# A change to a kernel

A Trainium2 kernel in raw Bass. Each change is traced through the code before it is run; then its result is given, and at the end why.

## The inputs

From the reference program:

~~~python
kernel_name = 'mk_metaformer_d1_conv_nchw512_r2_175e06'
~~~

The reference program's inputs, by name, type and shape:

~~~text
x: float32 [2, 256, 32, 32]
L0_conv_q_w1: float32 [128, 256]
L0_conv_q_g1: float32 [128]
L0_conv_q_b1: float32 [128]
L0_conv_q_w2: float32 [128, 128]
L0_conv_q_g2: float32 [128]
L0_conv_q_b2: float32 [128]
L0_conv_k_w1: float32 [128, 512]
L0_conv_k_g1: float32 [128]
L0_conv_k_b1: float32 [128]
L0_conv_k_w2: float32 [128, 128]
L0_conv_k_g2: float32 [128]
L0_conv_k_b2: float32 [128]
L0_conv_v_w: float32 [128, 512]
L0_conv_v_g: float32 [128]
L0_conv_v_b: float32 [128]
L0_conv_o_w: float32 [256, 128]
L0_conv_o_g: float32 [256]
L0_conv_o_b: float32 [256]
L0_ffn_Wg: float32 [256, 8]
L0_ffn_W1: float32 [8, 256, 1024]
L0_ffn_b1: float32 [8, 1024]
L0_ffn_W2: float32 [8, 1024, 256]
L0_ffn_b2: float32 [8, 256]
~~~

## The kernel

This version passes the check below. Parts that the changes do not touch are left out, as marked.

~~~python
from contextlib import ExitStack
import concourse.bass as bass
from concourse import mybir
F32 = mybir.dt.float32
F32R = mybir.dt.float32r
I32 = mybir.dt.int32
U32 = mybir.dt.uint32
ALU = mybir.AluOpType
ACT = mybir.ActivationFunctionType
AX = mybir.AxisListType
P = 128
B, C, N = 2, 256, 1024
TC = 128
KC = C // P
TOK = B * N
NBLK = TOK // P
UNIT = 512
UNITS = TOK // UNIT
BLKU = UNIT // P
E, H = 8, 1024
HJ = H // P
MBLK = TOK // P
LEAST = 4
BLOCKS = 2 * TOK // P + LEAST * E
TMAX = BLOCKS // 2
WIDE = 3
NQ = -(-(BLOCKS + E + MBLK) // WIDE) * WIDE
TILE = WIDE * P
HALF = NBLK // 2
ROW = C + E
RING = 4
WCOLS = KC * H + HJ * C
PIECE = WCOLS // HJ
SCALE = float(TC) ** -0.5
CHAN_EPS, TOK_EPS, GATE_EPS = 1e-6, 1e-5, 1e-6
def metaformer_kernel(nc, x_cn_d, x_tok_d, q1_d, q2_d, k1_d, k2_d, v_d, o_d, aff_d, og_d, ob_d,
                      wg_d, w1_d, b1_d, w2_d, b2_d, out_d):
    ctx = ExitStack()
    with ctx:
        def sb(name, shape, dt=F32, stack=ctx):
            return stack.enter_context(nc.sbuf_tensor(name, shape, dt))
        def sem(name):
            return ctx.enter_context(nc.semaphore(name))
        xs_d = nc.dram_tensor("xn_rows", (TOK, ROW), F32, kind="Internal").ap()
# ... lines 45 to 57 left out
        b1t = sb("b1t", [P, E * HJ])
        x1 = sb("x1", [P, NBLK, C])
        xn2 = sb("xn2", [P, NBLK, ROW])
        w_raw0 = sb("w_raw0", [P, WCOLS])
# ... lines 62 to 65 left out
        with ExitStack() as s:
            x_cn = sb("x_cn", [P, KC, TOK], stack=s)
            sq = [sb(f"sq{i}", [P, KC, UNIT], stack=s) for i in range(2)]
            std = sb("std", [P, UNITS, UNIT], stack=s)
# ... lines 70 to 80 left out
            og = sb("og", [P, C], stack=s)
            w_og = sb("w_og", [P, C], stack=s)
        with ExitStack() as s:
            pt_hi = [sb(f"pt_hi{i}", [P, N // P, UNIT], F32R, s) for i in range(2)]
            pt_lo = [sb(f"pt_lo{i}", [P, N // P, UNIT], F32R, s) for i in range(2)]
        s_w = ctx.enter_context(ExitStack())
        w_hi = [sb(f"w_hi{i}", [P, WCOLS], F32R, s_w) for i in range(2)]
        w_lo = [sb(f"w_lo{i}", [P, WCOLS], F32R, s_w) for i in range(2)]
        with ExitStack() as s:
            qk = [[sb(f"{n}{b}", [P, N], F32R, s) for n in ("q_hi", "q_lo", "k_hi", "k_lo")] for b in range(B)]
            vt = [[sb(f"{n}{b}", [P, N // P, TC], F32R, s) for n in ("vt_hi", "vt_lo")] for b in range(B)]
            prob = [sb(f"prob{i}", [P, N], stack=s) for i in range(2)]
        with ExitStack() as s:
            hot_r = sb("hot_r", [P, 2, HALF, P], F32R, s)
            hot_q = sb("hot_q", [P, 2, HALF, P], F32R, s)
        s_t = ctx.enter_context(ExitStack())
        h_raw = [sb(f"h_raw{i}", [P, TILE], stack=s_t) for i in range(RING)]
        h_hi = sb("h_hi", [P, HJ, TILE], F32R, s_t)
        h_lo = sb("h_lo", [P, HJ, TILE], F32R, s_t)
        x_hi = sb("x_hi", [P, KC, TILE], F32R, s_t)
        x_lo = sb("x_lo", [P, KC, TILE], F32R, s_t)
        b2b = sb("b2b", [P, E * C], stack=s_t)
        pad = sb("pad", [P, 4 * TOK + 2 * NBLK * TC + 2 * N - (RING + 2 * HJ + 2 * KC) * TILE - E * C], stack=s_t)
        score_next = sb("score_next", [P, WIDE, E])
        score = sb("score", [P, WIDE, E])
        s_y = ExitStack()
        with s_y:
            ctx_hi = sb("ctx_hi", [P, UNIT], F32R, s_y)
            ctx_lo = sb("ctx_lo", [P, UNIT], F32R, s_y)
            o_tmp = sb("o_tmp", [P, 2, C], stack=s_y)
            wo_hi = sb("wo_hi", [P, C], F32R, s_y)
            wo_lo = sb("wo_lo", [P, C], F32R, s_y)
            ob = sb("ob", [P, C], stack=s_y)
        s_y2 = ctx.enter_context(ExitStack())
        y_sum = sb("y_sum", [P, WIDE, C], stack=s_y2)
        y_out = sb("y_out", [P, WIDE, C], stack=s_y2)
        xg = sb("xg", [P, WIDE, ROW], stack=s_y2)
        gmax = sb("gmax", [P, B, KC])
        gsum = sb("gsum", [P, B, KC])
        gdot = sb("gdot", [P, B, KC])
        gvec = sb("gvec", [P, B, KC])
        kbias = sb("kbias", [P, B])
        vbias = sb("vbias", [P, B])
        rmax = sb("rmax", [P, NBLK])
        rneg = sb("rneg", [P, NBLK])
        rsum = sb("rsum", [P, NBLK])
        rinv = sb("rinv", [P, NBLK])
# ... lines 128 to 168 left out
        row_out = sb("row_out", [P, NQ], U32)
        idx_in = sb("idx_in", [P, WIDE], U32)
        idx_out = sb("idx_out", [P, WIDE], U32)
        banks = ctx.enter_context(nc.psum_tensor("banks", [P, 8, 512], F32))
        x_loaded = [sem(f"x_loaded{u}") for u in range(UNITS)]
        conv_loaded = sem("conv_loaded")
        xtok_loaded = sem("xtok_loaded")
        bias_loaded = sem("bias_loaded")
        w_loaded = [sem(f"w_loaded{i}") for i in range(2)]
        consts_made = sem("consts_made")
        pool_step = sem("pool_step")
        dve_step = sem("dve_step")
# ... lines 181 to 211 left out
        x1_ready = sem("x1_ready")
# ... lines 213 to 220 left out
        sel_ready = sem("sel_ready")
        rank_ready = sem("rank_ready")
        rank_taken = sem("rank_taken")
        hot_ready = sem("hot_ready")
        inv_ready = sem("inv_ready")
        inv_taken = sem("inv_taken")
        starts_ready = sem("starts_ready")
        table_step = sem("table_step")
        slots_ready = sem("slots_ready")
        xs_stored = sem("xs_stored")
        x1_stored = sem("x1_stored")
        x_gathered = sem("x_gathered")
        idx_in_set = sem("idx_in_set")
        idx_out_set = sem("idx_out_set")
        xg_turned = sem("xg_turned")
        xhi_done = sem("xhi_done")
        x_split = sem("x_split")
        l1_ready = sem("l1_ready")
        gelu_done = sem("gelu_done")
        h_hi_done = sem("h_hi_done")
        h_split = sem("h_split")
        l2_done = sem("l2_done")
        y_taken = sem("y_taken")
        y_ready = sem("y_ready")
        scores_kept = sem("scores_kept")
        score_moved = sem("score_moved")
        y_added = sem("y_added")
        y_free = sem("y_free")
        gathers_begun = sem("gathers_begun")
        adds_begun = sem("adds_begun")
        whi_done = sem("whi_done")
        w_split = sem("w_split")
        block = ctx.enter_context(nc.Block())
        PROJ = []
        for b in range(B):
            u, w = 2 * b, 2 * b + 1
            PROJ += [("q1", u), ("q1", w), ("q2", u), ("q2", w), ("k1", u), ("v", u), ("k1", w),
                     ("v", w), ("k2", u), ("k2", w)]
        AT = {item: n for n, item in enumerate(PROJ)}
        GROUPS = NBLK // BLKU
        XT_STEP = [4 * (i // 2) + 11 + i % 2 for i in range(NBLK // 2)]
        XT_BANK = [7] * 6 + [0, 1]
        STEPS = XT_STEP[-1] + 1
        LG_STEP, LG_BANK = (17, STEPS), (7, 2)
        RANK_STEP, RANK_BANK = (19, STEPS), (7, 3)
        INV_STEP, INV_BANK = (21, STEPS), (7, 4)
        def expert_range(eng, e):
            t0 = eng.value_load(starts[0:1, 0, e:e + 1], min_val=0, max_val=TMAX)
            t1 = eng.value_load(starts[0:1, 0, e + 1:e + 2], min_val=2, max_val=TMAX)
            odd0 = eng.value_load(starts[0:1, 1, e:e + 1], min_val=0, max_val=E)
            odd1 = eng.value_load(starts[0:1, 1, e + 1:e + 2], min_val=0, max_val=E)
            odd = eng.value_load(starts[0:1, 2, e:e + 1], min_val=0, max_val=1)
            return t0, t1, odd0, odd1, odd
        def load_expert(sp, e):
            raw = w_raw[e % 2]
            sp.dma_start(raw[:, 0:KC * H].rearrange("p (k h) -> p k h", k=KC),
                         w1_d[e].rearrange("(k p) h -> p k h", p=P)).then_inc(w_loaded[e % 2], 16)
            sp.dma_start(raw[:, KC * H:].rearrange("p (j d) -> p j d", j=HJ),
                         w2_d[e].rearrange("(j p) d -> p j d", p=P)).then_inc(w_loaded[e % 2], 16)
        @block.sync
        def _(sp):
            for u in range(UNITS):
                b, h = divmod(u, 2)
                sp.dma_start(x_cn[:, :, u * UNIT:(u + 1) * UNIT],
                             x_cn_d[b, :, h * UNIT:(h + 1) * UNIT].rearrange("(k p) n -> p k n", p=P)
                             ).then_inc(x_loaded[u], 16)
            for dst, src in ((w_q1, q1_d), (w_k1, k1_d), (w_v, v_d), (w_g, wg_d)):
                sp.dma_start(dst[:, :, :], src.rearrange("(k p) o -> p k o", p=P)).then_inc(conv_loaded, 16)
            for dst, src in ((w_q2, q2_d), (w_k2, k2_d), (w_o, o_d), (aff, aff_d),
                             (og, og_d.partition_broadcast(P)), (ob, ob_d.partition_broadcast(P))):
                sp.dma_start(dst[:, :], src).then_inc(conv_loaded, 16)
            sp.dma_start(x1[:, :, :], x_tok_d.rearrange("(i p) c -> p i c", p=P)).then_inc(xtok_loaded, 16)
            sp.dma_start(b1t[:, :], b1_d).then_inc(bias_loaded, 16)
            load_expert(sp, 0)
            sp.wait_ge(pv_ready, GROUPS)
            sp.dma_start(b2b[:, :], b2_d.partition_broadcast(P)).then_inc(bias_loaded, 16)
            def store_rows(half):
                sp.wait_ge(xn2_ready, HALF * (half + 1))
                sp.wait_ge(scores_ready, half + 1)
                sp.dma_start(xs_d[half * HALF * P:(half + 1) * HALF * P, :].rearrange("(i p) c -> p i c", p=P),
                             xn2[:, half * HALF:(half + 1) * HALF, :]).then_inc(xs_stored, 16)
            store_rows(0)
            sp.wait_ge(x1_ready, NBLK)
            sp.dma_start(out_d[0:TOK, :].rearrange("(i p) c -> p i c", p=P), x1[:, :, :]).then_inc(x1_stored, 16)
            sp.dma_start(out_d[TOK:TOK + TILE, :].rearrange("(i p) c -> p i c", p=P),
                         x1[:, 0:WIDE, :]).then_inc(x1_stored, 16)
            store_rows(1)
            sp.wait_ge(lg_ready, 2)
            load_expert(sp, 1)
            for e in range(2, E):
                sp.wait_ge(w_split, HJ * (e - 1))
                load_expert(sp, e)
        @block.gpsimd
        def _(pool):
            pool.memset(ident[:, :], 0.0).then_inc(pool_step, 1)
            pool.memset(below[:, :], -1.0).then_inc(pool_step, 1)
            pool.memset(avg[:, :], 1.0 / C).then_inc(consts_made, 1)
            pool.memset(ones[:, :], 1.0).then_inc(consts_made, 1)
            pool.memset(eps_c[:, :], CHAN_EPS).then_inc(consts_made, 1)
            pool.wait_ge(pool_step, 2)
            pool.affine_select(out=ident[:, :], in_=ident[:, :], compare_op=ALU.not_equal, fill=1.0, base=0,
                               pattern=[[-1, P]], channel_multiplier=1).then_inc(consts_made, 1)
            pool.affine_select(out=below[:, :], in_=below[:, :], compare_op=ALU.is_ge, fill=0.0, base=0,
                               pattern=[[-1, P]], channel_multiplier=1).then_inc(consts_made, 1)
            io = dict(allow_small_or_imprecise_dtypes=True)
            pool.iota(iota_r[:, :], [[1, P]], base=0, channel_multiplier=0, **io).then_inc(consts_made, 1)
            pool.iota(iota_e[:, :], [[1, E]], base=0, channel_multiplier=0, **io).then_inc(consts_made, 1)
            pool.iota(iota_blk[:, :, :], [[0, E], [P, MBLK]], base=0, channel_multiplier=0, **io
                      ).then_inc(consts_made, 1)
            pool.memset(seg[:, :, :], 1.0).then_inc(pool_step, 1)
            pool.wait_ge(pool_step, 3)
            pool.memset(seg[:, :, 0:1], 0.0).then_inc(consts_made, 1)
            pool.iota(run[0][:, :], [[TOK, E]], base=0, channel_multiplier=0, **io).then_inc(consts_made, 1)
            pool.memset(slot_id[:, :], 0.0).then_inc(consts_made, 1)
            pool.iota(token_id[:, :], [[P, NBLK]], base=1, channel_multiplier=1, **io).then_inc(consts_made, 1)
            pool.iota(spare_row[:, :].rearrange("p (a w) -> p a w", w=WIDE),
                      [[0, NQ // WIDE], [P, WIDE]], base=TOK + 1, channel_multiplier=1, **io).then_inc(consts_made, 1)
            pool.wait_ge(pv_ready, GROUPS)
            pool.wait_ge(w_loaded[0], 32)
            for k in range(HJ):
                c = slice(k * PIECE, (k + 1) * PIECE)
                pool.tensor_copy(w_hi[0][:, c], w_raw[0][:, c]).then_inc(whi_done, 1)
                pool.wait_ge(whi_done, k + 1)
                pool.tensor_tensor(w_lo[0][:, c], w_raw[0][:, c], w_hi[0][:, c].bitcast(F32),
                                   ALU.subtract).then_inc(w_split, 1)
            def gather(n, block):
                pool.tensor_copy(idx_in[:, :], row_in[:, bass.ds(block, WIDE)]).then_inc(idx_in_set, 1)
                pool.wait_ge(idx_in_set, n + 1)
                pool.sem_inc(gathers_begun, 1)
                for i in range(WIDE):
                    pool.indirect_dma_start(xg[:, i, :], None, xs_d,
                                            bass.IndirectOffsetOnAxis(ap=idx_in[:, i:i + 1], axis=0)
                                            ).then_inc(x_gathered, 16)
            pool.wait_ge(starts_ready, 1)
            pool.wait_ge(slots_ready, 1)
            pool.wait_ge(xs_stored, 32)
            gather(0, 0)
            pool.wait_ge(x1_stored, 32)
            def tile(t, block, width):
                pool.wait_ge(xg_turned, t + 1)
                pool.wait_ge(scores_kept, t + 1)
                pool.wait_ge(x_gathered, (t + 1) * (16 * WIDE))
                gather(t + 1, block + width)
                pool.tensor_copy(idx_out[:, :], row_out[:, bass.ds(block, WIDE)]).then_inc(idx_out_set, 1)
                pool.wait_ge(idx_out_set, t + 1)
                pool.wait_ge(y_ready, t + 1)
                pool.sem_inc(adds_begun, 1)
                for i in range(width):
                    pool.indirect_dma_start(out_d, bass.IndirectOffsetOnAxis(ap=idx_out[:, i:i + 1], axis=0),
                                            y_out[:, i, :], None, compute_op=ALU.add).then_inc(y_added, 16)
                pool.wait_ge(y_added, (block + width) * 16)
                pool.sem_inc(y_free, 1)
            pool.sem_inc(y_free, 1)
            for e in range(E):
                t0, t1, odd0, odd1, odd = expert_range(pool, e)
                with pool.If(odd):
                    tile(t0, t0 * 2 + odd0, WIDE)
                with pool.Else():
                    tile(t0, t0 * 2 + odd0, 2)
                with pool.Fori(t0 + 1, t1) as t:
                    tile(t, t * 2 + odd1, 2)
            t1 = pool.value_load(starts[0:1, 0, E:E + 1], min_val=2, max_val=TMAX)
            pool.wait_ge(x_gathered, (t1 + 1) * (16 * WIDE))
        @block.scalar
        def _(act):
            act.wait_ge(consts_made, 13)
            act.wait_ge(conv_loaded, 16 * 10)
            for u in range(UNITS):
                act.wait_ge(centred, u + 1)
                if u >= 2:
                    act.wait_ge(var_ready, u - 1)
                act.activation(sq[u % 2][:, :, :], x_cn[:, :, u * UNIT:(u + 1) * UNIT], ACT.Square
                               ).then_inc(sq_ready, 1)
            for u in range(UNITS):
                act.wait_ge(var_ready, u + 1)
                act.activation(std[:, u, :], banks[:, 4 + u, :], ACT.Sqrt, bias=eps_c[:, :]).then_inc(std_ready, 1)
            def take(kind, u):
                n = AT[kind, u]
                b = u // 2
                act.wait_ge(proj_ready, n + 1)
                if u >= 2:
                    if kind in ("q1", "k1"):
                        act.wait_ge(proj_ready, AT[kind[0] + "2", u - 2] + 1)
                    elif kind == "v":
                        act.wait_ge(vt_ready, u - 1)
                    else:
# ... lines 407 to 412 left out
            def vt_high(u):
                act.wait_ge(vt_ready, u + 1)
                act.activation(vt[u // 2][0][:, u % 2 * BLKU:(u % 2 + 1) * BLKU, :],
                               banks[:, 5 + u % 2, :].rearrange("p (i c) -> p i c", i=BLKU), ACT.Copy
                               ).then_inc(vt_hi_done, 1)
# ... lines 418 to 436 left out
            def exp_row(r):
                act.wait_ge(rmax_ready, r + 1)
                if r >= 2:
                    act.wait_ge(t_ready, 2 * (r - 1))
                act.activation(prob[r % 2][:, :].rearrange("p (h m) -> p h m", h=2),
                               banks[:, 2 * (r % 2):2 * (r % 2) + 2, :], ACT.Exp, bias=rneg[:, r:r + 1], scale=SCALE,
                               accum_out=rsum[:, r:r + 1]).then_inc(exp_done, 1)
            def pt_high(r, h):
                g, i = divmod(r, BLKU)
                act.wait_ge(t_ready, 2 * r + h + 1)
                if g >= 2:
                    act.wait_ge(pv_ready, g - 1)
                act.activation(pt_hi[g % 2][:, 4 * h:4 * h + 4, i * P:(i + 1) * P],
                               banks[:, 4 + h, :].rearrange("p (m n) -> p m n", m=4), ACT.Copy
                               ).then_inc(pt_hi_done, 1)
            act.wait_ge(k_split, UNITS)
            def ctx_high(g):
                act.wait_ge(pv_ready, g + 1)
                if g:
                    act.wait_ge(o_ready, 2 * g)
                act.activation(ctx_hi[:, :], banks[:, 6, :], ACT.Copy).then_inc(ctx_hi_done, 1)
            def token_norm(g):
                act.wait_ge(nmr_ready, g + 1)
                for i in range(g * BLKU, (g + 1) * BLKU):
                    act.activation(xn2[:, i, 0:C], x1[:, i, :], ACT.Identity, bias=nmr[:, i:i + 1],
                                   scale=rstd_i[:, i:i + 1].bitcast(F32)).then_inc(xn2_ready, 1)
            def xt_copy(i):
                act.wait_ge(xt_ready, i + 1)
                act.activation(xt2[:, 2 * i:2 * i + 2, :, :],
                               banks[:, XT_BANK[i], :].rearrange("p (i k n) -> p i k n", i=2, k=KC), ACT.Copy
                               ).then_inc(xt_copied, 1)
            def gate_exp(half):
                act.wait_ge(shifted, half + 1)
                act.activation(gate[:, :, :], lg[:, :, :], ACT.Exp).then_inc(expd, 1)
# ... lines 471 to 485 left out
            def x_high(n):
                act.wait_ge(xg_turned, n + 1)
                act.activation(x_hi[:, :, :], banks[:, 6:8, 0:TILE], ACT.Copy
                               ).then_inc(xhi_done, 1)
            def tile(t, e, width, split):
                w = width * P
                for j in range(HJ):
                    act.wait_ge(l1_ready, t * HJ + (j + 1))
                    act.wait_ge(h_split, t * HJ + (j + 1))
                    act.activation(h_raw[j % RING][:, 0:w], banks[:, j % RING, 0:w], ACT.Gelu,
                                   bias=b1t[:, e * HJ + j:e * HJ + j + 1]).then_inc(gelu_done, 1)
                    if split and e + 1 < E:
                        if j == 0:
                            act.wait_ge(w_loaded[(e + 1) % 2], 32 * ((e + 1) // 2 + 1))
                            act.wait_ge(l2_done, t * HJ + HJ)
                        c = slice(j * PIECE, (j + 1) * PIECE)
                        act.activation(w_hi[(e + 1) % 2][:, c], w_raw[(e + 1) % 2][:, c], ACT.Copy
                                       ).then_inc(whi_done, 1)
                x_high(t + 1)
            act.sem_inc(gelu_done, RING)
            x_high(0)
            act.wait_ge(bias_loaded, 32)
            act.wait_ge(starts_ready, 1)
            for e in range(E):
                t0, t1, _, _, odd = expert_range(act, e)
                with act.If(odd):
                    tile(t0, e, WIDE, True)
                with act.Else():
                    tile(t0, e, 2, True)
                with act.Fori(t0 + 1, t1) as t:
                    tile(t, e, 2, False)
        @block.vector
        def _(dve):
            steps = [0]
            def then(ins):
                steps[0] += 1
                ins.then_inc(dve_step, 1)
                dve.wait_ge(dve_step, steps[0])
# ... lines 524 to 530 left out
            def norm(u):
                c = x_cn[:, :, u * UNIT:(u + 1) * UNIT]
                dve.wait_ge(std_ready, u + 1)
                then(dve.reciprocal(std[:, u, :], std[:, u, :]))
                dve.tensor_tensor(c, c, std[:, u:u + 1, :].broadcast_to([P, KC, UNIT]), ALU.mult
                                  ).then_inc(normed, 1)
            def global_max(b):
                dve.wait_ge(normed, 2 * b + 2)
                then(dve.tensor_reduce(gmax[:, b, :], x_cn[:, :, b * N:(b + 1) * N], AX.X, ALU.max))
                dve.tensor_scalar(gmax[:, b, :], gmax[:, b, :], -1.0, None, ALU.mult).then_inc(gmax_ready, 1)
            def global_vector(b):
                dve.wait_ge(gexp_ready, KC * (b + 1))
                for k in range(KC):
                    then(dve.scalar_tensor_tensor(sq[k][:, :, :].rearrange("p h n -> p (h n)"), sq[k][:, :, :].rearrange("p h n -> p (h n)"), 1.0 / N, x_cn[:, k, b * N:(b + 1) * N],
                                                  ALU.mult, ALU.mult, accum_out=gdot[:, b, k:k + 1]))
                then(dve.reciprocal(gsum[:, b, :], gsum[:, b, :]))
                dve.tensor_tensor(gvec[:, b, :], gdot[:, b, :], gsum[:, b, :], ALU.mult).then_inc(gvec_ready, 1)
                dve.wait_ge(gproj_ready, b + 1)
                dve.tensor_scalar(kbias[:, b:b + 1], banks[:, 4, 2 * b:2 * b + 1], aff[:, 4:5], aff[:, 5:6],
                                  ALU.mult, ALU.add).then_inc(dve_step, 1)
                dve.tensor_scalar(vbias[:, b:b + 1], banks[:, 4, 2 * b + 1:2 * b + 2], aff[:, 8:9], aff[:, 9:10],
                                  ALU.mult, ALU.add).then_inc(gbias_ready, 1)
                steps[0] += 1
            def split(kind, u, raw, done):
                hi, lo = qk[u // 2][0:2] if kind == "q2" else qk[u // 2][2:4]
                dve.wait_ge(proj_out, AT[kind, u] + 1)
                c = slice(u % 2 * UNIT, (u % 2 + 1) * UNIT)
                then(dve.tensor_copy(hi[:, c], raw[u % 2][:, :]))
                dve.tensor_tensor(lo[:, c], raw[u % 2][:, :], hi[:, c].bitcast(F32), ALU.subtract).then_inc(done, 1)
            def vt_low(u):
                dve.wait_ge(vt_hi_done, u + 1)
                c = slice(u % 2 * BLKU, (u % 2 + 1) * BLKU)
                hi, lo = vt[u // 2]
                dve.tensor_tensor(lo[:, c, :], banks[:, 5 + u % 2, :].rearrange("p (i c) -> p i c", i=BLKU),
                                  hi[:, c, :].bitcast(F32), ALU.subtract).then_inc(vt_split, 1)
# ... lines 566 to 569 left out
            norm(3)
            then(dve.tensor_tensor(w_og[:, :], w_o[:, :], og[:, :], ALU.mult))
            then(dve.tensor_copy(wo_hi[:, :], w_og[:, :]))
            dve.tensor_tensor(wo_lo[:, :], w_og[:, :], wo_hi[:, :].bitcast(F32), ALU.subtract).then_inc(wo_split, 1)
# ... lines 574 to 582 left out
            def row_max(r):
                dve.wait_ge(s_ready, r + 1)
                then(dve.tensor_reduce(rmax[:, r:r + 1], banks[:, 2 * (r % 2):2 * (r % 2) + 2, :], AX.XY, ALU.max))
                dve.tensor_scalar(rneg[:, r:r + 1], rmax[:, r:r + 1], -SCALE, None, ALU.mult).then_inc(rmax_ready, 1)
            def pt_low(r, h):
                g, i = divmod(r, BLKU)
                dve.wait_ge(pt_hi_done, 2 * r + h + 1)
                c = pt_hi[g % 2][:, 4 * h:4 * h + 4, i * P:(i + 1) * P]
                dve.tensor_tensor(pt_lo[g % 2][:, 4 * h:4 * h + 4, i * P:(i + 1) * P],
                                  banks[:, 4 + h, :].rearrange("p (m n) -> p m n", m=4), c.bitcast(F32),
                                  ALU.subtract).then_inc(pt_split, 1)
            def out_rows(g, pair):
# ... lines 595 to 598 left out
                for i in range(2):
                    k = g * BLKU + 2 * pair + i
                    ins = dve.scalar_tensor_tensor(o_tmp[:, i, :], banks[:, 7, i * C:(i + 1) * C], rinv[:, k:k + 1],
                                                   ob[:, :], ALU.mult, ALU.add)
                    if i == 0:
                        ins.then_inc(dve_step, 1)
# ... lines 605 to 609 left out
                for i in range(2):
                    k = g * BLKU + 2 * pair + i
                    dve.scalar_tensor_tensor(x1[:, k, :], o_tmp[:, i, :], 0.0, x1[:, k, :], ALU.max, ALU.add
                                             ).then_inc(x1_ready, 1)
                for i in range(2):
                    k = g * BLKU + 2 * pair + i
                    dve.wait_ge(x1_ready, k + 1)
                    dve.bn_stats(bst[:, k, :], x1[:, k, :]).then_inc(dve_step, 1)
                steps[0] += 2
                dve.wait_ge(dve_step, steps[0])
# ... lines 620 to 624 left out
            def inverse_std(g):
                c = slice(g * BLKU, (g + 1) * BLKU)
                y = rstd_i[:, c].bitcast(F32)
                then(dve.tensor_scalar(rv[:, c], mv[:, c, 1], TOK_EPS, None, ALU.add))
                dve.tensor_scalar(rhv[:, c], rv[:, c], -0.5, None, ALU.mult).then_inc(dve_step, 1)
                steps[0] += 1
                then(dve.tensor_scalar(ri0[:, c], rv[:, c].bitcast(I32), 1, None, ALU.logical_shift_right))
                then(dve.tensor_scalar(rstd_i[:, c], ri0[:, c], -1.0, float(0x5F3759DF), ALU.mult, ALU.add))
                for _ in range(3):
                    then(dve.tensor_tensor(rt[:, c], y, rhv[:, c], ALU.mult))
                    then(dve.tensor_tensor(rt[:, c], rt[:, c], y, ALU.mult))
                    then(dve.scalar_tensor_tensor(y, rt[:, c], 1.5, y, ALU.add, ALU.mult))
                dve.scalar_tensor_tensor(nmr[:, c], mv[:, c, 0], -1.0, y, ALU.mult, ALU.mult).then_inc(nmr_ready, 1)
            spread = [P, HALF, E]
            spread2 = [P, 2, HALF, E]
            def route_gates(half):
# ... lines 641 to 648 left out
                then(dve.tensor_tensor(gate[:, :, :], gate[:, :, :], g1[:, :].unsqueeze(2).broadcast_to(spread),
                                       ALU.mult))
                for i in range(HALF):
                    dve.max(top8[:, i, :], gate[:, i, :]).then_inc(dve_step, 1)
# ... lines 653 to 663 left out
                then(dve.tensor_tensor(g1[:, :], top8[:, :, 0], top8[:, :, 1], ALU.add))
                then(dve.tensor_scalar(g1[:, :], g1[:, :], GATE_EPS, None, ALU.add))
                then(dve.reciprocal(g1[:, :], g1[:, :]))
                then(dve.tensor_tensor(topg[:, :, :], top8[:, :, 0:2].rearrange("p i k -> p k i"),
                                       g1[:, :].unsqueeze(1).broadcast_to([P, 2, HALF]), ALU.mult))
                then(dve.tensor_tensor(scored[:, :, :, :], hot_e[:, :, :, :],
                                       topg[:, :, :].unsqueeze(3).broadcast_to(spread2), ALU.mult))
                dve.tensor_tensor(xn2[:, half * HALF:(half + 1) * HALF, C:], scored[:, 0, :, :], scored[:, 1, :, :],
                                  ALU.add).then_inc(scores_ready, 1)
            def route_ranks(half):
                dve.wait_ge(rank_ready, half + 1)
                bank = banks[:, RANK_BANK[half], :]
                then(dve.tensor_tensor_scan(incl[:, :, :].rearrange("p e i -> p (e i)"),
                                            seg[:, :, :].rearrange("p e i -> p (e i)"), bank[:, E * HALF:2 * E * HALF],
                                            0.0, ALU.mult, ALU.add))
                then(dve.tensor_tensor(incl[:, :, :], incl[:, :, :], run[half][:, :].unsqueeze(2)
                                       .broadcast_to([P, E, HALF]), ALU.add))
# ... lines 681 to 685 left out
                then(dve.tensor_tensor(pos3[:, :, :, :], hot_e[:, :, :, :],
                                       rank[:, :, :].rearrange("p e i -> p i e").unsqueeze(1).broadcast_to(spread2),
                                       ALU.mult))
                then(dve.tensor_reduce(posf[:, :, :], pos3[:, :, :, :], AX.X, ALU.add))
                then(dve.tensor_copy(posi[:, :, :], posf[:, :, :]))
                then(dve.tensor_scalar(qi[:, :, :], posi[:, :, :], 7, None, ALU.logical_shift_right))
                then(dve.tensor_scalar(ri[:, :, :], posi[:, :, :], P - 1, None, ALU.bitwise_and))
                then(dve.tensor_copy(qf[:, :, :], qi[:, :, :]))
                then(dve.tensor_copy(rf[:, :, :], ri[:, :, :]))
                if half:
                    dve.wait_ge(inv_ready, half)
                for k in range(2):
                    for i in range(HALF):
                        b = half * HALF + i
                        dve.tensor_scalar(hot_r[:, k, i, :], iota_r[:, :], rf[:, k, i:i + 1], None, ALU.is_equal
                                          ).then_inc(hot_ready, 1)
                        dve.tensor_scalar(hot_q[:, k, i, :], iota_r[:, :], qf[:, k, i:i + 1], token_id[:, b:b + 1],
                                          ALU.is_equal, ALU.mult).then_inc(hot_ready, 1)
            def take_inverse(half):
                dve.wait_ge(inv_ready, half + 1)
                flat = slot_local[:, :, :].rearrange("p e m -> p (e m)")
                if half == 0:
                    dve.tensor_copy(flat, banks[:, INV_BANK[0], 0:P]).then_inc(inv_taken, 1)
                else:
                    dve.wait_ge(inv_taken, 1)
                    dve.tensor_tensor(flat, flat, banks[:, INV_BANK[1], 0:P], ALU.add).then_inc(inv_taken, 1)
            dve.wait_ge(xtok_loaded, 16)
            for step in range(STEPS):
                if step < NBLK:
                    row_max(step)
                if 1 <= step <= NBLK:
                    pt_low(step - 1, 0)
                    pt_low(step - 1, 1)
                if step >= 8 and step % 4 == 0 and step // 4 - 2 < GROUPS:
                    g = step // 4 - 2
                    dve.wait_ge(ctx_hi_done, g + 1)
                    dve.tensor_tensor(ctx_lo[:, :], banks[:, 6, :], ctx_hi[:, :].bitcast(F32),
                                      ALU.subtract).then_inc(ctx_split, 1)
                if step == LG_STEP[0]:
                    route_gates(0)
                if step == RANK_STEP[0]:
                    route_ranks(0)
                if step == INV_STEP[0]:
                    take_inverse(0)
                if step >= 9 and step % 4 in (1, 2) and step // 4 - 2 < GROUPS:
                    out_rows(step // 4 - 2, step % 4 - 1)
                    if step % 4 == 2:
                        inverse_std(step // 4 - 2)
            route_gates(1)
            route_ranks(1)
            then(dve.tensor_tensor(count[:, :], run[2][:, :], run[0][:, :], ALU.subtract))
            then(dve.tensor_tensor(over[:, :, :], count[:, :].unsqueeze(2).broadcast_to([P, E, MBLK]),
                                   iota_blk[:, :, :], ALU.is_gt))
            then(dve.tensor_reduce(blocks[:, :], over[:, :, :], AX.X, ALU.add))
            then(dve.tensor_scalar(blocks_i[:, :], blocks[:, :], float(LEAST), None, ALU.max))
            then(dve.tensor_scalar(parts_i[:, 0, :], blocks_i[:, :], 1, None, ALU.logical_shift_right))
            then(dve.tensor_scalar(parts_i[:, 1, :], blocks_i[:, :], 1, None, ALU.bitwise_and))
            then(dve.tensor_copy(parts[:, :, :], parts_i[:, :, :]))
            pa, pb = parts, parts_b
            for sh in (1, 2, 4):
                then(dve.tensor_copy(pb[:, :, 0:sh], pa[:, :, 0:sh]))
                then(dve.tensor_tensor(pb[:, :, sh:], pa[:, :, sh:], pa[:, :, :E - sh], ALU.add))
                pa, pb = pb, pa
            then(dve.memset(starts[0:1, :, :], 0))
            then(dve.tensor_copy(starts[0:1, 2, 0:E], parts_i[0:1, 1, :]))
            dve.tensor_copy(starts[0:1, 0:2, 1:], pa[0:1, :, :]).then_inc(starts_ready, 1)
            dve.wait_ge(starts_ready, 1)
            take_inverse(1)
            dve.wait_ge(inv_taken, 2)
            for e in range(E):
                t0 = dve.value_load(starts[0:1, 0, e:e + 1], min_val=0, max_val=TMAX)
                odd0 = dve.value_load(starts[0:1, 1, e:e + 1], min_val=0, max_val=E)
                dve.tensor_copy(slot_id[:, bass.ds(t0 * 2 + odd0, MBLK)], slot_local[:, e, :]).then_inc(table_step, 1)
                dve.wait_ge(table_step, e + 1)
            then(dve.tensor_scalar(row_f[:, :], slot_id[:, :], -1.0, 0.0, ALU.add, ALU.max))
            then(dve.tensor_copy(row_in[:, :], row_f[:, :]))
            then(dve.scalar_tensor_tensor(empty[:, :], slot_id[:, :], 0.0, spare_row[:, :], ALU.is_equal, ALU.mult))
            then(dve.scalar_tensor_tensor(row_f[:, :], slot_id[:, :], -1.0, empty[:, :], ALU.add, ALU.add))
            dve.tensor_copy(row_out[:, :], row_f[:, :]).then_inc(slots_ready, 1)
            def x_low(n):
                dve.wait_ge(xhi_done, n + 1)
                dve.tensor_tensor(x_lo[:, :, :], banks[:, 6:8, 0:TILE], x_hi[:, :, :].bitcast(F32),
                                  ALU.subtract).then_inc(x_split, 1)
            def tile_scores(n):
                dve.wait_ge(x_gathered, (n + 1) * (16 * WIDE))
                dve.wait_ge(score_moved, n)
                dve.tensor_copy(score_next[:, :, :], xg[:, :, C:]).then_inc(scores_kept, 1)
            def move_scores(n):
                dve.wait_ge(scores_kept, n + 1)
                dve.tensor_copy(score[:, :, :], score_next[:, :, :]).then_inc(score_moved, 1)
            def tile(t, e, width, split):
                w = width * P
                for j in range(HJ):
                    dve.wait_ge(gelu_done, t * HJ + (j + 1 + RING))
                    dve.wait_ge(l2_done, t * HJ + (j + 1))
                    dve.tensor_copy(h_hi[:, j, 0:w], h_raw[j % RING][:, 0:w]).then_inc(h_hi_done, 1)
                    dve.wait_ge(h_hi_done, t * HJ + (j + 1))
                    dve.tensor_tensor(h_lo[:, j, 0:w], h_raw[j % RING][:, 0:w], h_hi[:, j, 0:w].bitcast(F32),
                                      ALU.subtract).then_inc(h_split, 1)
                    if split and e + 1 < E:
                        c = slice(j * PIECE, (j + 1) * PIECE)
                        dve.wait_ge(whi_done, HJ * (e + 1) + j + 1)
                        dve.tensor_tensor(w_lo[(e + 1) % 2][:, c], w_raw[(e + 1) % 2][:, c],
                                          w_hi[(e + 1) % 2][:, c].bitcast(F32), ALU.subtract).then_inc(w_split, 1)
                tile_scores(t + 1)
                x_low(t + 1)
                dve.wait_ge(l2_done, t * HJ + 2 * HJ)
                for i in range(width):
                    ins = dve.tensor_tensor(y_sum[:, i, :], banks[:, 4 + i % 2, i // 2 * C:(i // 2 + 1) * C],
                                            b2b[:, e * C:(e + 1) * C], ALU.add)
                ins.then_inc(y_taken, 1)
                dve.wait_ge(y_free, t + 1)
                dve.wait_ge(y_taken, t + 2)
                dve.wait_ge(score_moved, t + 1)
                for i in range(width):
                    ins = dve.tensor_scalar(y_out[:, i, :], y_sum[:, i, :], score[:, i, e:e + 1], None, ALU.mult)
                ins.then_inc(y_ready, 1)
                dve.wait_ge(y_ready, t + 1)
                move_scores(t + 1)
            dve.sem_inc(h_split, RING)
            dve.sem_inc(y_taken, 1)
            dve.wait_ge(x_gathered, 16 * WIDE)
            dve.tensor_copy(score_next[:, :, :], xg[:, :, C:]).then_inc(scores_kept, 1)
            move_scores(0)
            x_low(0)
            dve.wait_ge(bias_loaded, 32)
            for e in range(E):
                t0, t1, _, _, odd = expert_range(dve, e)
                with dve.If(odd):
                    tile(t0, e, WIDE, True)
                with dve.Else():
                    tile(t0, e, 2, True)
                with dve.Fori(t0 + 1, t1) as t:
                    tile(t, e, 2, False)
        @block.tensor
        def _(pe):
            def product3(out, a_hi, a_lo, b_hi, b_lo, start, stop):
                pe.matmul(out, a_hi, b_hi, start=start, stop=False)
                pe.matmul(out, a_hi, b_lo, start=False, stop=False)
                return pe.matmul(out, a_lo, b_hi, start=False, stop=stop)
            pe.wait_ge(consts_made, 13)
            for u in range(UNITS):
                pe.wait_ge(x_loaded[u], 16)
                for k in range(KC):
                    ins = pe.matmul(banks[:, u, :], avg[:, :], x_cn[:, k, u * UNIT:(u + 1) * UNIT],
                                    start=k == 0, stop=k == KC - 1)
                ins.then_inc(mean_ready, 1)
# ... lines 833 to 855 left out
            def project_global(b):
                pe.wait_ge(gvec_ready, b + 1)
                if b:
                    pe.wait_ge(gbias_ready, b)
                else:
                    pe.wait_ge(std_ready, 1)
                for i, w in enumerate((w_k1, w_v)):
                    for k in range(KC):
                        ins = pe.matmul(banks[:, 4, 2 * b + i:2 * b + i + 1], w[:, k, :], gvec[:, b, k:k + 1],
                                        start=k == 0, stop=k == KC - 1)
                ins.then_inc(gproj_ready, 1)
            def turn_v(u):
                pe.wait_ge(proj_out, AT["v", u] + 1)
                if u >= 2:
                    pe.wait_ge(vt_split, u - 1)
                else:
                    pe.wait_ge(std_ready, UNITS)
                for i in range(BLKU):
                    ins = pe.transpose(banks[:, 5 + u % 2, i * P:(i + 1) * P], vr[u % 2][:, i * P:(i + 1) * P],
                                       ident[:, :])
                ins.then_inc(vt_ready, 1)
# ... lines 877 to 901 left out
            def turn(r):
                pe.wait_ge(exp_done, r + 1)
                for h in range(2):
                    if r:
                        pe.wait_ge(pt_split, 2 * (r - 1) + h + 1)
                    for m in range(4):
                        ins = pe.transpose(banks[:, 4 + h, m * P:(m + 1) * P],
                                           prob[r % 2][:, (4 * h + m) * P:(4 * h + m + 1) * P], ident[:, :])
                    ins.then_inc(t_ready, 1)
            def context(g, quarter):
                if quarter == 0:
                    pe.wait_ge(pt_split, 2 * BLKU * (g + 1))
                    if g:
                        pe.wait_ge(ctx_split, g)
                v_hi, v_lo = vt[g // 2]
                for m in (2 * quarter, 2 * quarter + 1):
                    ins = product3(banks[:, 6, :], v_hi[:, m, :], v_lo[:, m, :],
                                   pt_hi[g % 2][:, m, :], pt_lo[g % 2][:, m, :], m == 0, m == 7)
                if quarter == 3:
                    ins.then_inc(pv_ready, 1)
# ... lines 922 to 950 left out
            def logits(half):
                pe.wait_ge(xt_copied, HALF // 2 * (half + 1))
                for i in range(HALF):
                    for k in range(KC):
                        ins = pe.matmul(banks[:, LG_BANK[half], i * E:(i + 1) * E], xt2[:, half * HALF + i, k, :],
                                        w_g[:, k, :], start=k == 0, stop=k == KC - 1)
                ins.then_inc(lg_ready, 1)
            def ranks(half):
                pe.wait_ge(sel_ready, half + 1)
                if half == 0:
                    pe.wait_ge(o_taken, 6)
                chosen = sel[:, :, :].rearrange("p e i -> p (e i)")
                bank = banks[:, RANK_BANK[half], :]
                pe.matmul(bank[:, 0:E * HALF], below[:, :], chosen, start=True, stop=True)
                pe.matmul(bank[:, E * HALF:2 * E * HALF], ones[:, :], chosen, start=True, stop=True
                          ).then_inc(rank_ready, 1)
            def inverse(half):
                if half == 0:
                    pe.wait_ge(xt_copied, 6)
                for m in range(2 * HALF):
                    k, i = divmod(m, HALF)
                    pe.wait_ge(hot_ready, 2 * (2 * HALF * half + m + 1))
                    ins = pe.matmul(banks[:, INV_BANK[half], 0:P], hot_r[:, k, i, :], hot_q[:, k, i, :],
                                    start=m == 0, stop=m == 2 * HALF - 1)
                ins.then_inc(inv_ready, 1)
# ... lines 976 to 999 left out
            def turn_x(n):
                pe.wait_ge(x_gathered, (n + 1) * (16 * WIDE))
                for i in range(WIDE):
                    for k in range(KC):
                        ins = pe.transpose(banks[:, 6 + k, i * P:(i + 1) * P], xg[:, i, k * P:(k + 1) * P],
                                           ident[:, :])
                ins.then_inc(xg_turned, 1)
            def layer1(t, e, j, width):
                pe.wait_ge(gelu_done, t * HJ + (j + 1))
                w = width * P
                for k in range(KC):
                    c = slice(k * H + j * P, k * H + (j + 1) * P)
                    ins = product3(banks[:, j % RING, 0:w], w_hi[e % 2][:, c], w_lo[e % 2][:, c], x_hi[:, k, 0:w],
                                   x_lo[:, k, 0:w], k == 0, k == KC - 1)
                ins.then_inc(l1_ready, 1)
            def layer2(t, e, j, width):
                pe.wait_ge(h_split, t * HJ + (j + 1 + RING))
                if j == 0:
                    pe.wait_ge(y_taken, t + 1)
                c = slice(KC * H + j * C, KC * H + (j + 1) * C)
                for i in range(width):
                    r = slice(i * P, (i + 1) * P)
                    out = banks[:, 4 + i % 2, i // 2 * C:(i // 2 + 1) * C]
                    pe.matmul(out, h_hi[:, j, r], w_hi[e % 2][:, c], start=j == 0 and i < 2, stop=False,
                              skip_group_check=width == WIDE)
                    pe.matmul(out, h_hi[:, j, r], w_lo[e % 2][:, c], start=False, stop=False,
                              skip_group_check=width == WIDE)
                    ins = pe.matmul(out, h_lo[:, j, r], w_hi[e % 2][:, c], start=False, stop=j == HJ - 1,
                                    skip_group_check=width == WIDE)
                ins.then_inc(l2_done, 1)
            def tile(t, e, width):
                pe.wait_ge(x_split, t + 1)
                for j in range(RING):
                    layer1(t, e, j, width)
                for j in range(RING, HJ):
                    layer2(t, e, j - RING, width)
                    layer1(t, e, j, width)
                turn_x(t + 1)
                for j in range(HJ - RING, HJ):
                    layer2(t, e, j, width)
            pe.sem_inc(l2_done, HJ)
            turn_x(0)
            pe.wait_ge(starts_ready, 1)
            for e in range(E):
                t0, t1, _, _, odd = expert_range(pe, e)
                pe.wait_ge(w_split, HJ * (e + 1))
                with pe.If(odd):
                    tile(t0, e, WIDE)
                with pe.Else():
                    tile(t0, e, 2)
                with pe.Fori(t0 + 1, t1) as t:
                    tile(t, e, 2)
def kernel(**inputs):
    import numpy as np
# ... lines 1054 to 1058 left out
    cn = np.ascontiguousarray(x.reshape(B, C, N))
    tok = np.ascontiguousarray(cn.transpose(0, 2, 1).reshape(TOK, C))
    aff = np.stack([a[n] for n in ("q_g1", "q_b1", "q_g2", "q_b2", "k_g1", "k_b1", "k_g2", "k_b2", "v_g", "v_b")],
                   axis=1)
# ... lines 1063 to 1069 left out
    args = [nc.dram_tensor(k, v.shape, mybir.dt.from_np(v.dtype), kind="ExternalInput").ap()
            for k, v in arrays.items()]
    out = nc.dram_tensor("out_rows", (TOK + TILE, C), F32, kind="ExternalOutput").ap()
    metaformer_kernel(nc, *args, out)
    rows = run_bass_kernel_spmd(nc, [arrays], core_ids=[0]).results[0]["out_rows"][:TOK]
    return np.ascontiguousarray(rows.reshape(B, N, C).transpose(0, 2, 1)).reshape(shape)
~~~

## The check

Each version is built for the chip and then run in the instruction-level simulator with its race detector on. The run must end, and the outputs must be finite and agree with the reference within bounds. A version can fail by a data race, a semaphore race, a deadlock, NaN or inf, wrong values, a read of memory that it has not written, or a refusal by the build. The simulator fills memory that was never written with NaN and refuses most reads of bytes that still belong to an earlier tile.

## Change 1, to the kernel above

~~~diff
--- before.py
+++ after.py
@@ -101,7 +101,6 @@
         x_lo = sb("x_lo", [P, KC, TILE], F32R, s_t)
         b2b = sb("b2b", [P, E * C], stack=s_t)
         pad = sb("pad", [P, 4 * TOK + 2 * NBLK * TC + 2 * N - (RING + 2 * HJ + 2 * KC) * TILE - E * C], stack=s_t)
-        score_next = sb("score_next", [P, WIDE, E])
         score = sb("score", [P, WIDE, E])
         s_y = ExitStack()
         with s_y:
@@ -241,12 +240,12 @@
         h_split = sem("h_split")
         l2_done = sem("l2_done")
         y_taken = sem("y_taken")
-        y_ready = sem("y_ready")
+        y_weighted = sem("y_weighted")
         scores_kept = sem("scores_kept")
-        score_moved = sem("score_moved")
         y_added = sem("y_added")
-        y_free = sem("y_free")
         gathers_begun = sem("gathers_begun")
+        scores_begun = sem("scores_begun")
+        weights_begun = sem("weights_begun")
         adds_begun = sem("adds_begun")
         whi_done = sem("whi_done")
         w_split = sem("w_split")
@@ -302,8 +301,6 @@
             store_rows(0)
             sp.wait_ge(x1_ready, NBLK)
             sp.dma_start(out_d[0:TOK, :].rearrange("(i p) c -> p i c", p=P), x1[:, :, :]).then_inc(x1_stored, 16)
-            sp.dma_start(out_d[TOK:TOK + TILE, :].rearrange("(i p) c -> p i c", p=P),
-                         x1[:, 0:WIDE, :]).then_inc(x1_stored, 16)
             store_rows(1)
             sp.wait_ge(lg_ready, 2)
             load_expert(sp, 1)
@@ -335,6 +332,9 @@
             pool.iota(token_id[:, :], [[P, NBLK]], base=1, channel_multiplier=1, **io).then_inc(consts_made, 1)
             pool.iota(spare_row[:, :].rearrange("p (a w) -> p a w", w=WIDE),
                       [[0, NQ // WIDE], [P, WIDE]], base=TOK + 1, channel_multiplier=1, **io).then_inc(consts_made, 1)
+            pool.wait_ge(xtok_loaded, 16)
+            pool.dma_start(out_d[TOK:TOK + TILE, :].rearrange("(i p) c -> p i c", p=P),
+                           x1[:, 0:WIDE, :]).then_inc(y_added, 16)
             pool.wait_ge(pv_ready, GROUPS)
             pool.wait_ge(w_loaded[0], 32)
             for k in range(HJ):
@@ -355,31 +355,39 @@
             pool.wait_ge(slots_ready, 1)
             pool.wait_ge(xs_stored, 32)
             gather(0, 0)
-            pool.wait_ge(x1_stored, 32)
-            def tile(t, block, width):
+            pool.wait_ge(x1_stored, 16)
+            def tile(t, e, block, width):
+                pool.wait_ge(x_gathered, (t + 1) * (16 * WIDE))
+                pool.sem_inc(scores_begun, 1)
+                pool.tensor_copy(score[:, :, :], xg[:, :, C:]).then_inc(scores_kept, 1)
+                pool.wait_ge(scores_kept, t + 1)
                 pool.wait_ge(xg_turned, t + 1)
-                pool.wait_ge(scores_kept, t + 1)
-                pool.wait_ge(x_gathered, (t + 1) * (16 * WIDE))
                 gather(t + 1, block + width)
+                pool.wait_ge(y_added, block * 16 + 16)
                 pool.tensor_copy(idx_out[:, :], row_out[:, bass.ds(block, WIDE)]).then_inc(idx_out_set, 1)
                 pool.wait_ge(idx_out_set, t + 1)
-                pool.wait_ge(y_ready, t + 1)
+                pool.wait_ge(y_taken, t + 2)
+                pool.sem_inc(weights_begun, 1)
+                for i in range(width):
+                    ins = pool.tensor_scalar(y_out[:, i, :], y_sum[:, i, :], score[:, i, e:e + 1], None, ALU.mult)
+                ins.then_inc(y_weighted, 1)
+                pool.wait_ge(y_weighted, t + 2)
                 pool.sem_inc(adds_begun, 1)
                 for i in range(width):
                     pool.indirect_dma_start(out_d, bass.IndirectOffsetOnAxis(ap=idx_out[:, i:i + 1], axis=0),
                                             y_out[:, i, :], None, compute_op=ALU.add).then_inc(y_added, 16)
-                pool.wait_ge(y_added, (block + width) * 16)
-                pool.sem_inc(y_free, 1)
-            pool.sem_inc(y_free, 1)
+            pool.sem_inc(y_weighted, 1)
             for e in range(E):
                 t0, t1, odd0, odd1, odd = expert_range(pool, e)
                 with pool.If(odd):
-                    tile(t0, t0 * 2 + odd0, WIDE)
+                    tile(t0, e, t0 * 2 + odd0, WIDE)
                 with pool.Else():
-                    tile(t0, t0 * 2 + odd0, 2)
+                    tile(t0, e, t0 * 2 + odd0, 2)
                 with pool.Fori(t0 + 1, t1) as t:
-                    tile(t, t * 2 + odd1, 2)
+                    tile(t, e, t * 2 + odd1, 2)
+            odd1 = pool.value_load(starts[0:1, 1, E:E + 1], min_val=0, max_val=E)
             t1 = pool.value_load(starts[0:1, 0, E:E + 1], min_val=2, max_val=TMAX)
+            pool.wait_ge(y_added, t1 * 32 + odd1 * 16 + 16)
             pool.wait_ge(x_gathered, (t1 + 1) * (16 * WIDE))
         @block.scalar
         def _(act):
@@ -710,6 +718,7 @@
                     dve.wait_ge(inv_taken, 1)
                     dve.tensor_tensor(flat, flat, banks[:, INV_BANK[1], 0:P], ALU.add).then_inc(inv_taken, 1)
             dve.wait_ge(xtok_loaded, 16)
+            dve.wait_ge(y_added, 16)
             for step in range(STEPS):
                 if step < NBLK:
                     row_max(step)
@@ -766,13 +775,6 @@
                 dve.wait_ge(xhi_done, n + 1)
                 dve.tensor_tensor(x_lo[:, :, :], banks[:, 6:8, 0:TILE], x_hi[:, :, :].bitcast(F32),
                                   ALU.subtract).then_inc(x_split, 1)
-            def tile_scores(n):
-                dve.wait_ge(x_gathered, (n + 1) * (16 * WIDE))
-                dve.wait_ge(score_moved, n)
-                dve.tensor_copy(score_next[:, :, :], xg[:, :, C:]).then_inc(scores_kept, 1)
-            def move_scores(n):
-                dve.wait_ge(scores_kept, n + 1)
-                dve.tensor_copy(score[:, :, :], score_next[:, :, :]).then_inc(score_moved, 1)
             def tile(t, e, width, split):
                 w = width * P
                 for j in range(HJ):
@@ -787,26 +789,15 @@
                         dve.wait_ge(whi_done, HJ * (e + 1) + j + 1)
                         dve.tensor_tensor(w_lo[(e + 1) % 2][:, c], w_raw[(e + 1) % 2][:, c],
                                           w_hi[(e + 1) % 2][:, c].bitcast(F32), ALU.subtract).then_inc(w_split, 1)
-                tile_scores(t + 1)
                 x_low(t + 1)
                 dve.wait_ge(l2_done, t * HJ + 2 * HJ)
+                dve.wait_ge(y_weighted, t + 1)
                 for i in range(width):
                     ins = dve.tensor_tensor(y_sum[:, i, :], banks[:, 4 + i % 2, i // 2 * C:(i // 2 + 1) * C],
                                             b2b[:, e * C:(e + 1) * C], ALU.add)
                 ins.then_inc(y_taken, 1)
-                dve.wait_ge(y_free, t + 1)
-                dve.wait_ge(y_taken, t + 2)
-                dve.wait_ge(score_moved, t + 1)
-                for i in range(width):
-                    ins = dve.tensor_scalar(y_out[:, i, :], y_sum[:, i, :], score[:, i, e:e + 1], None, ALU.mult)
-                ins.then_inc(y_ready, 1)
-                dve.wait_ge(y_ready, t + 1)
-                move_scores(t + 1)
             dve.sem_inc(h_split, RING)
             dve.sem_inc(y_taken, 1)
-            dve.wait_ge(x_gathered, 16 * WIDE)
-            dve.tensor_copy(score_next[:, :, :], xg[:, :, C:]).then_inc(scores_kept, 1)
-            move_scores(0)
             x_low(0)
             dve.wait_ge(bias_loaded, 32)
             for e in range(E):
~~~

### Trace

1. Hunks in order.
 - Buffer `score_next` (WIDE*E fp32, 96 bytes per partition) is dropped.
 - Semaphores `y_ready`, `score_moved` and `y_free` go. `y_weighted`, `scores_begun` and `weights_begun` come.
 - SP loses the store of the spare rows `out_d[TOK:TOK+TILE]`, so `x1_stored` now ends at 16.
 - Pool gains that store, after `xtok_loaded`, and it increments `y_added` by 16.
 - Pool `tile` takes `e`. It now copies `score` from `xg`, waits on earlier adds at a new place, and multiplies `y_sum` by `score` into `y_out`.
 - The Pool tail waits for the total of `y_added`.
 - DVE waits `y_added` 16 before the step loop. It loses `tile_scores`, `move_scores` and the multiply, and it waits `y_weighted` before `y_sum`.

2. Layout. `score_next` was allocated outside `s_t`, after `pad`. The pad length is 4*TOK + 2*NBLK*TC + 2*N less the `s_t` tiles, so `s_t` ends where the `qk`/`vt`/`prob` region ends. `score` therefore lies above that region and below `s_y`. Removing 96 bytes moves later buffers together. `s_y` against `s_y2` keeps the same overlay, and 96 is a multiple of 32. No new alias arises.

3. Does the moved spare-row store read `x1` before it is loaded, or while it changes? Pool runs `pool.wait_ge(xtok_loaded, 16)`, and the only load of `x1` increments that by 16. The printed write of `x1` is in `out_rows`, called from step 9. DVE passes `dve.wait_ge(y_added, 16)` before step 0. Lines 595-609 of `out_rows` are partly left out, but every call to it follows that wait. The stored values are raw tokens rather than updated ones. These rows are cut off by `[:TOK]` on the host, so only finiteness matters. Closed.

4. Can DVE's wait for 16 be met by some other increment? The next increments of `y_added` are the adds, issued after `pool.wait_ge(y_added, block * 16 + 16)`, which is 16 at block 0. They also need `slots_ready`, which DVE raises after the loop. Only the plain store can meet it. The Trainium skill says a DMA's data has all landed only at the full 16, and that is the value waited for. Both kinds of DMA are issued by Pool.

 Could the early wait hang? Before it, Pool waits only on its own `pool_step` and on `xtok_loaded`, whose DMA SP issues without waiting. No.

5. `y_added` across trips. Every tile adds 16 per block, and tile t starts with `block` blocks already issued, so the level is 16 + 16*block.
 - Say expert 0 has 5 blocks: t0=0, t1=2, odd=1. Tile 0 is WIDE at block 0, waits 16, then issues three adds, level 64.
 - Tile 1 has block 1*2+1=3 and waits 3*16+16=64, the exact total, then goes to 96.
 - Expert 1 then starts at t0=2, odd0=1, block 5, and waits 96.
 - The tail waits `t1 * 32 + odd1 * 16 + 16`. Total blocks are 2*t1 + odd1, so this is the exact final total.
 Every wait names the full count of what is in flight, so no partial completion can satisfy it. Only one more `value_load` is added on Pool, 42 against DVE's 56.

6. Are the sources of in-flight adds protected now that the end-of-tile wait is gone? Adds read `idx_out` and `y_out`. The new wait stands before `pool.tensor_copy(idx_out...)` and before the multiply into `y_out`, so both are rewritten only after the earlier adds land. The accumulates on `out_d` also stay separated between tiles. The `gather` that now runs while adds are in flight reads `xs_d` and writes `xg` and `idx_in`, none of them touched by the adds. The first add also follows `x1_stored` 16, so the base rows are in place.

7. `xg`, `idx_in` and `score`. Tile t begins with `x_gathered` at (t+1)*48, the full count after gathers 0..t: t=0 gives 48, t=1 gives 96. Then Pool writes `score` and waits `scores_kept` t+1, then `xg_turned` t+1, then `gather(t + 1, ...)`. The copy out of `xg` is complete, PE's transposes are complete, and the DMAs reading `idx_in` are complete. DVE no longer reads `xg`, so the removed x_gathered waits in DVE guarded nothing that remains.

 Is `score` overwritten while tile t-1's multiply reads it? Tile t-1 ends with `pool.wait_ge(y_weighted, t + 1)` in terms of t, before tile t's copy. For t=1 that value is 2: one from `pool.sem_inc(y_weighted, 1)`, one from tile 0. Closed.

8. Only the last of two or three multiplies carries `y_weighted`. Does it cover the earlier ones? The Trainium skill warns that consecutive Pool instructions are no barrier between cores, but says the queue is strict FIFO per Q7 and that an instruction completes when all eight cores are done. Each core finishes its earlier shares first, so the last completion covers all three. The operands are also partition-local, and the score copy before them is followed by an explicit wait. The DMA reading `y_out` comes after `y_weighted` t+2. Closed.

9. `y_sum` handshake. DVE tile t waits `y_weighted` t+1, writes `y_sum`, and raises `y_taken` to t+2 (1 comes from `dve.sem_inc`). Pool waits `y_taken` t+2, reads, and raises `y_weighted` to t+2.
 - t=0: DVE needs 1, from Pool's initial increment. Pool needs 2. Level becomes 2.
 - t=1: DVE needs 2. Pool needs 3.
 - The last tile is the same, with t = t1-1.
 DVE's in-order stream with one increment on its last add covers the earlier adds. PE still waits `y_taken` t+1 before reusing banks 4 and 5.

10. Cycle search. Pool tile t waits `y_taken` t+2, hence DVE tile t, hence all `l2_done` of PE tile t. In PE tile t, `turn_x(t + 1)` waits for gather t+1, which Pool issues before its `y_taken` wait. `gather(t+1)` needs `xg_turned` t+1, made in PE tile t-1, and the previous tile's multiply. DVE's `x_low(t + 1)` waits on ACT's `x_high(t + 1)`, which follows `turn_x(t + 1)`. Pool's wait on earlier adds needs DMAs only. No ring closes, and tile 0 starts from `gather(0, 0)`. At the end, gather t1 is issued by tile t1-1, and the tail waits for it.

11. Legality. `y_sum`, `score`, `xg` and `y_out` are all SBUF, so Pool touches no PSUM. `tensor_scalar` gets a [P, 1] fp32 scalar and fp32 tensors. The Trainium skill does not list this form for Pool by name, but describes ordinary elementwise work on it. The semaphore count is unchanged. The plain Pool DMA has equal dtypes, and its destination is rearranged on the DRAM side only. The removed names do not appear in any printed line that remains.

12. Weighing. The arithmetic is the same product moved to another engine, so values should agree. The riskiest new access is Pool's write of `y_out` with earlier adds possibly in flight, and `pool.wait_ge(y_added, block * 16 + 16)` closes it. The remaining doubt is the Pool operand form and hidden lines. The forecast is a pass.

Verdict before the run: it passes the check (chance of passing: 87 in 100).

### Result

The version passed the check.

## Why change 1 passed

A near version failed with a data race:

~~~text
RaceCondition: Single-core race (core 0)
WRITE(x1) without proper synchronization with prior op READ(x1) that updates y_added to 16, but this WRITE only waited on y_added >= 0. The prior op is SDMA packets on SWDGE queue 0 (qPoolDynamic) engines 0,1,2,3,4,5,6,7,8,9,10,11,12,13,14,15 (#0 on engine 0).
Prior Instruction I-124 :  PL DMACopy wait:S[xtok_loaded]>=16 out=[dt.float32@out_rows_set+524288:[[256, 128], [32768, 3], [1, 256]]] in=[dt.float32@x1_set:[[4096, 128], [256, 3], [1, 256]]] queue=qPoolDynamic mode=Copy oob_is_err=True cce_op=AluOpType.bypass single_packet=False ant_dge_precooked=False  update:S[y_added]+=16
[cut]
~~~

From that version to this one:

~~~diff
--- before.py
+++ after.py
@@ -719,4 +719,5 @@
                     dve.tensor_tensor(flat, flat, banks[:, INV_BANK[1], 0:P], ALU.add).then_inc(inv_taken, 1)
             dve.wait_ge(xtok_loaded, 16)
+            dve.wait_ge(y_added, 16)
             for step in range(STEPS):
                 if step < NBLK:
~~~

The easiest place to break was the relocated spare-row store. Pool now issues it right after `pool.wait_ge(xtok_loaded, 16)`, reading `x1[:, 0:WIDE, :]`, while DVE later rewrites `x1[:, k, :]` in `out_rows`. In the old kernel SP issued that store after `sp.wait_ge(x1_ready, NBLK)`, so the printed `x1` writes were already done; that order left with the SP lines.

What replaces it is `dve.wait_ge(y_added, 16)`, placed before the step loop and so before every `out_rows` call. The Trainium skill's DMA page says data has landed only at the full 16, and the store alone can bring `y_added` there: later adds follow `slots_ready`, which DVE raises after the loop.

The near version lacks just that line. Its message names I-124, the Pool DMACopy reading `x1_set` and updating `y_added` to 16, against a WRITE of `x1` that "only waited on y_added >= 0". The writing instruction is cut off; likely it is the `scalar_tensor_tensor` into `x1[:, k, :]`. The deciding rule, that a compute engine's write must wait for the completion of an earlier DMA read of the same bytes, comes from the message and the DMA page.

The other reuse, `y_out` and `idx_out` under in-flight adds, is held by `pool.wait_ge(y_added, block * 16 + 16)`.

The trace in hindsight. The forecast was right. Step 3 decided it, by finding `dve.wait_ge(y_added, 16)` ahead of every `out_rows` call; step 4 showed that only the store can meet it. Step 12 ranked `y_out` as the riskiest access, whereas the near version broke at the `x1` read.

Step 11's "The semaphore count is unchanged" is true. Three names go (`y_ready`, `score_moved`, `y_free`) and three come (`y_weighted`, `scores_begun`, `weights_begun`), so that count does hold; 

Step 3 left `out_rows` lines unseen but needed only its call site. Step 11's doubt about the Pool `tensor_scalar` form is settled by the pass for the build and simulator; on a chip, not run.

To carry over. When a DMA that reads a buffer is moved ahead of the buffer's in-place update, check that the updating engine waits for that DMA's full completion count before its first write.
